# A change to a kernel

A Trainium2 kernel in Tile for eight cores. Each change is traced through the code before it is run; then its result is given, and at the end why.

## The inputs

From the reference program:

~~~python
kernel_name = 'mk_adj_preln_d1_adj_512_c73bf2'
_drawn_inputs = setup_float32
def setup_float32(seed: int = 0):
    np.random.seed(seed)
    _w = jnp.asarray
    def _rec_inputs():
        import jax
        import jax.numpy as jnp
        _gk = jax.random.key(0)
        x = -0.0002928 + 1 * jax.random.normal(jax.random.fold_in(_gk, 1), (16, 1024, 512), jnp.float32)
        _w = (1.0 + jnp.arange(1024, dtype=jnp.float32)) ** -0.5
        _w = _w / _w.mean()
        _pij = jnp.clip(0.0078125 * _w[:, None] * _w[None, :], 0.0, 1.0)
        _a = jax.random.uniform(jax.random.fold_in(_gk, 2), (1024, 1024)) < _pij
        _a = jnp.logical_or(_a, jnp.eye(1024, dtype=bool))
        _af = _a.astype(jnp.float32)
        adj = _af
        return x, adj
    x, adj = _rec_inputs()
    def _L0_gnn_setup():
        import jax, jax.numpy as jnp
        import numpy as np
        B, N, D = (4, 2048, 512)
        H, HD = (8, 64)
        key = jax.random.key(0)
        ks = jax.random.split(key, 6)
        x = jax.random.normal(ks[0], (B, N, D), dtype=jnp.float32)
        adj = (jax.random.uniform(ks[1], (N, N)) < 0.1).astype(jnp.float32)
        adj = jnp.maximum(adj, jnp.eye(N, dtype=jnp.float32))
        s = 0.02
        Wq = jax.random.normal(ks[2], (D, H * HD), dtype=jnp.float32) * s
        Wk = jax.random.normal(ks[3], (D, H * HD), dtype=jnp.float32) * s
        Wv = jax.random.normal(ks[4], (D, H * HD), dtype=jnp.float32) * s
        bq = jnp.zeros((H * HD,), dtype=jnp.float32)
        bk = jnp.zeros((H * HD,), dtype=jnp.float32)
        bv = jnp.zeros((H * HD,), dtype=jnp.float32)
        return {'x': x, 'adj': adj, 'Wq': Wq, 'bq': bq, 'Wk': Wk, 'bk': bk, 'Wv': Wv, 'bv': bv}
    _L0_gnn_all = _L0_gnn_setup()
    _L0_gnn_in = {k: v for k, v in _L0_gnn_all.items() if k in ('Wq', 'bq', 'Wk', 'bk', 'Wv', 'bv', )}
    del _L0_gnn_all
    return {
        "x": x,
        "adj": adj,
        "L0_gnn_Wq": _L0_gnn_in["Wq"],
        "L0_gnn_bq": _L0_gnn_in["bq"],
        "L0_gnn_Wk": _L0_gnn_in["Wk"],
        "L0_gnn_bk": _L0_gnn_in["bk"],
        "L0_gnn_Wv": _L0_gnn_in["Wv"],
        "L0_gnn_bv": _L0_gnn_in["bv"],
    }
def setup_float32(seed=0):
    import zlib
    import numpy as np
    out = dict(_drawn_inputs(seed))
    spreads = {'L0_gnn_bq': (0.0, 0.8), 'L0_gnn_bk': (0.0, 0.8), 'L0_gnn_bv': (0.0, 0.1)}
    factors = {'L0_gnn_Wq': 7.476, 'L0_gnn_Wk': 6.99}
    for name, (base, spread) in spreads.items():
        noise = np.random.default_rng([zlib.crc32(name.encode()), seed]).standard_normal(out[name].shape)
        drawn = base * np.exp(spread * noise) if base else spread * noise
        out[name] = jnp.asarray(drawn.astype(out[name].dtype))
    for name, factor in factors.items():
        out[name] = (out[name] * factor).astype(out[name].dtype)
    return out
def setup_inputs():
    return {k: jnp.asarray(v).astype(jnp.bfloat16) for k, v in setup_float32(0).items()}
~~~

## The kernel

This version passes the check below.

~~~python
import concourse.bass as bass
import concourse.tile as tile
from concourse import mybir
from concourse.masks import make_identity
from concourse.libnrt import PhysicalAddress, get_dma_mask_from_physical, logical_to_physical_core_id
ACT = mybir.ActivationFunctionType
ALU = mybir.AluOpType
BF = mybir.dt.bfloat16
F32 = mybir.dt.float32
ET = mybir.EngineType
def input_shard_spec():
    return {}
def kernel(tc, ins, outs):
    nc = tc.nc
    units = [(0, hp, qh * 512, 512) for hp in range(4) for qh in range(2)]
    units += [(1, hp, qh * 512, 512) for qh in range(2) for hp in (0, 1)]
    units += [(1, 2, 0, 512), (1, 3, 0, 256), (1, 3, 256, 256)]
    units += [(1, hp, q0, 256) for q0 in (512, 768) for hp in (2, 3)]
    steps = [(u, i) for u, unit in enumerate(units) for i in range(unit[3] // 128)]
    first_step = [steps.index((u, 0)) for u in range(len(units))]
    pieces = [
        (0, range(0, 8), 0, 256),
        (0, range(0, 8), 256, 256),
        (1, range(0, 4), 0, 256),
        (1, range(4, 8), 0, 256),
        (1, range(0, 2), 256, 256),
        (1, range(2, 4), 256, 256),
        (1, range(4, 6), 256, 256),
        (1, range(6, 7), 256, 256),
        (1, range(7, 8), 256, 256),
    ]
    place = []
    for b, hp, q0, qn in units:
        own = range(q0 // 128, (q0 + qn) // 128)
        hits = []
        for c, (pb, ts, c0, cn) in enumerate(pieces):
            both = [t for t in own if t in ts]
            if pb == b and both and c0 <= hp * 128 < c0 + cn:
                hits.append((c, both[0] - own[0], len(both), both[0] - ts[0], hp * 128 - c0))
        place.append(hits)
    order = [(c, u) for u, hits in enumerate(place) for c, *_ in hits]
    opens = {c: min(u for d, u in order if d == c) for c in range(len(pieces))}
    closes = {c: max(u for d, u in order if d == c) for c in range(len(pieces))}
    with tc.sbuf_pool(name="flags", bufs=1) as fp:
        flags = fp.tile([128, 8], F32, name="flags")
        need = fp.tile([1, 1], mybir.dt.int32, name="need")
        fast_path(tc, ins, outs, units, steps, first_step, pieces, place, opens, closes, flags, need)
        bad = nc.values_load(need[0:1, 0:1], min_val=0, max_val=1)
        with tc.If(bad != 0):
            exact_path(tc, ins, outs)
def fast_path(tc, ins, outs, units, steps, first_step, pieces, place, opens, closes, flags, need):
    nc = tc.nc
    x, adj = ins["x"], ins["adj"]
    wq, wk, wv = ins["L0_gnn_Wq"], ins["L0_gnn_Wk"], ins["L0_gnn_Wv"]
    bq, bk, bv = ins["L0_gnn_bq"], ins["L0_gnn_bk"], ins["L0_gnn_bv"]
    out = outs[0]
    G, npieces = len(steps), len(pieces)
    with (
        tc.sbuf_pool(name="const", bufs=1) as cp,
        tc.sbuf_pool(name="work", bufs=1) as wp,
        tc.psum_pool(name="ps", bufs=1) as pp,
    ):
        lands = [
            nc.dram_tensor(f"land{c}", [8, 128, len(ts) * cn], BF, kind="Internal")[:]
            for c, (_, ts, _, cn) in enumerate(pieces[:4])
        ]
        xs = cp.tile([128, 16, 512], BF, name="xs")
        wq_s = cp.tile([128, 4, 512], BF, name="wq_s")
        wk_s = cp.tile([128, 4, 512], BF, name="wk_s")
        wv_s = cp.tile([128, 4, 512], BF, name="wv_s")
        bqk = cp.tile([128, 2, 4], BF, name="bqk")
        bv_s = cp.tile([128, 512], BF, name="bv_s")
        ident = cp.tile([128, 128], BF, name="ident")
        neghalf = cp.tile([128, 4], F32, name="neghalf")
        bqk32 = cp.tile([128, 2, 4], F32, name="bqk32")
        hT = [cp.tile([128, 8, 4, 128], BF, name=f"hT{b}") for b in range(2)]
        hn0 = cp.tile([128, 8, 512], BF, name="hn0")
        hn1 = cp.tile([128, 8, 512], BF, name="hn1")
        land4 = cp.tile([128, 8, 512], BF, name="land4")
        QT = [cp.tile([128, 4, 1024], BF, name=f"QT{b}") for b in range(2)]
        KT = [cp.tile([128, 4, 1024], BF, name=f"KT{b}") for b in range(2)]
        V = [cp.tile([128, 8, 8, 65], BF, name=f"V{b}") for b in range(2)]
        maskT = cp.tile([128, 8, 1024], BF, name="maskT")
        sum_all = cp.tile([128, 128], F32, name="sum_all")
        mv = cp.tile([128, 16, 2], F32, name="mv")
        rstd = cp.tile([128, 16], F32, name="rstd")
        lands = [a.rearrange("r p f -> p r f") for a in lands]
        lands += [land4[:], hT[0][:].rearrange("p t d q -> p t (d q)"), hn1[:]]
        lands += [hn0[:, 4 * k : 4 * k + 4, :].rearrange("p t (h f) -> p (t h) f", h=2) for k in range(2)]
        pid = nc.sync.partition_id()
        xv = x.rearrange("b (t p) d -> p (b t) d", p=128)[:, bass.ds(pid * 16, 16), :]
        wqv = wq.rearrange("(k p) n -> p k n", p=128)
        nc.scalar.dma_start(out=wq_s[:, 0:2, :], in_=wqv[:, 0:2, :])
        for t in range(4):
            nc.sync.dma_start(out=xs[:, t, :], in_=xv[:, t, :])
        nc.scalar.dma_start(out=wq_s[:, 2:4, :], in_=wqv[:, 2:4, :])
        nc.sync.dma_start(out=wk_s[:], in_=wk.rearrange("(k p) n -> p k n", p=128))
        nc.sync.dma_start(out=xs[:, 4:6, :], in_=xv[:, 4:6, :])
        nc.sync.dma_start(out=xs[:, 6:8, :], in_=xv[:, 6:8, :])
        nc.sync.dma_start(out=wv_s[:], in_=wv.rearrange("(k p) n -> p k n", p=128))
        nc.sync.dma_start_transpose(out=maskT[:, :, 0:512], in_=adj[0:512, :])
        nc.sync.dma_start_transpose(out=maskT[:, :, 512:1024], in_=adj[512:1024, :])
        for t in range(8, 16, 4):
            nc.sync.dma_start(out=xs[:, t : t + 4, :], in_=xv[:, t : t + 4, :])
        warm = cp.tile([128, 512], BF, name="warm")
        nc.vector.memset(warm[:], 0.0)
        nc.vector.memset(flags[:], 1.0)
        with tc.manual_schedule(engines={ET.Pool}):
            make_identity(nc, ident[:])
            nc.gpsimd.memset(neghalf[:], -0.5)
            with nc.allow_non_contiguous_dma("bias"):
                nc.gpsimd.dma_start(out=bqk[:, 0, :], in_=bq.rearrange("(h p) -> p h", p=128))
                nc.gpsimd.dma_start(out=bqk[:, 1, :], in_=bk.rearrange("(h p) -> p h", p=128))
        def ln_stats(ts):
            sts = []
            for n, t in enumerate(ts):
                st = wp.tile([128, 6], F32, name="st", bufs=4)
                sts.append(st)
                nc.vector.bn_stats(out=st[:], in_=xs[:, t, :])
                if n:
                    nc.vector.bn_aggr(out=mv[:, t - 1, :], in_=sts[n - 1][:])
            nc.vector.bn_aggr(out=mv[:, ts[-1], :], in_=sts[-1][:])
        def ln_rstd(ts):
            r, n = rstd[:, ts[0] : ts[-1] + 1], len(ts)
            nc.gpsimd.tensor_scalar(
                out=r, in0=mv[:, ts[0] : ts[-1] + 1, 1], scalar1=1e-5, scalar2=1.0, op0=ALU.add, op1=ALU.mult
            )
            nc.gpsimd.tensor_tensor(out=r, in0=r, in1=neghalf[:, :n], op=ALU.pow)
        def psum(tag, shape, dt):
            return pp.tile(shape, dt, name="f_" + tag, tag="S" if tag == "S" else "FP", bufs=3 if tag == "S" else 2)
        def ln_norm(t, hn):
            nc.vector.tensor_scalar(
                out=hn, in0=xs[:, t, :], scalar1=mv[:, t, 0:1], scalar2=rstd[:, t : t + 1],
                op0=ALU.subtract, op1=ALU.mult,
            )
        def ln_turn(tag, t, hn, eng):
            ps = psum(tag, [128, 4, 128], BF)
            for d in range(4):
                nc.tensor.transpose(ps[:, d, :], hn[:, d * 128 : (d + 1) * 128], ident[:])
            relu(hT[0][:, t, :, :], ps[:], eng)
        def relu(dst, src, eng):
            if eng:
                nc.scalar.activation(dst, src, ACT.Relu)
            else:
                nc.vector.tensor_scalar(out=dst, in0=src, scalar1=0.0, scalar2=None, op0=ALU.max)
        def qk_tile(ps, which, t):
            w = wq_s if which == 0 else wk_s
            for d in range(4):
                nc.tensor.matmul(
                    ps[:, t * 128 : (t + 1) * 128], lhsT=w[:, d, 0:128], rhs=hT[0][:, t, d, :],
                    start=(t == 0 and d == 0), stop=(t == 3 and d == 3), skip_group_check=True,
                )
        def mask_ne(half, k0, n):
            m = maskT[:, k0 : k0 + n, half * 512 : (half + 1) * 512]
            nc.vector.tensor_scalar(out=m, in0=m, scalar1=0.0, scalar2=None, op0=ALU.not_equal)
        def bias_residual(t):
            nc.gpsimd.tensor_tensor(out=xs[:, t, :], in0=xs[:, t, :], in1=bv_s[:], op=ALU.add)
        def f_qk(tag, b, which, hp, half, eng=0):
            w = wq_s if which == 0 else wk_s
            ps = psum(tag, [128, 512], F32)
            for d in range(4):
                nc.tensor.matmul(
                    ps[:], lhsT=w[:, d, hp * 128 : (hp + 1) * 128], rhs=hT[b][:, 4 * half : 4 * half + 4, d, :],
                    start=(d == 0), stop=(d == 3),
                )
                if d == 1:
                    yield
            qk_out(ps, b, which, hp, half, eng)
        def qk_out(ps, b, which, hp, half, eng):
            dsl = (QT[b] if which == 0 else KT[b])[:, hp, half * 512 : (half + 1) * 512]
            if eng:
                nc.scalar.activation(dsl, ps[:], ACT.Identity, bias=bqk32[:, which, hp : hp + 1])
            else:
                nc.vector.tensor_scalar(
                    out=dsl, in0=ps[:], scalar1=bqk32[:, which, hp : hp + 1], scalar2=None, op0=ALU.add
                )
        def v_mms(ps, b, kt, ds=range(4)):
            for d in ds:
                nc.tensor.matmul(ps, lhsT=hT[b][:, kt, d, :], rhs=wv_s[:, d, :], start=(d == 0), stop=(d == 3))
        def v_out(ps, b, kt, eng):
            src = ps.rearrange("p (h d) -> p h d", h=8)
            if eng:
                nc.scalar.activation(V[b][:, kt, :, 0:64], src, ACT.Copy)
            else:
                nc.vector.tensor_copy(V[b][:, kt, :, 0:64], src)
        def f_v(tag, b, kt, eng=0):
            ps = psum(tag, [128, 512], F32)
            v_mms(ps[:], b, kt, (0, 1))
            yield
            v_mms(ps[:], b, kt, (2, 3))
            v_out(ps[:], b, kt, eng)
        P, pvt = {}, {}
        def s_step(g):
            u, i = steps[g]
            b, hp, q0, qn = units[u]
            P[(u, i)] = wp.tile([128, 2, 2, 512], BF, name="P", bufs=13)
            tiles = []
            n = 512 // qn
            for r in range(2):
                ps = psum("S", [128, 2, 512], F32)
                for k in range(n):
                    kt = (2 * i + r) * n + k
                    for j in range(2):
                        nc.tensor.matmul(
                            ps[:, j, k * qn : (k + 1) * qn],
                            lhsT=KT[b][64 * j : 64 * j + 64, hp, kt * 128 : (kt + 1) * 128],
                            rhs=QT[b][64 * j : 64 * j + 64, hp, q0 : q0 + qn],
                            start=(k == 0), stop=(k == n - 1), skip_group_check=True,
                        )
                tiles.append(ps)
            return tiles
        def exp_step(g, tiles, r):
            nc.scalar.activation(P[steps[g]][:, r, :, :], tiles[r][:], ACT.Exp, scale=0.125)
        def s_exp(g):
            tiles = s_step(g)
            for r in range(2):
                exp_step(g, tiles, r)
        def mask_half(g, r, rows=slice(0, 256), heads=range(2), eng=None):
            u, i = steps[g]
            b, hp, q0, qn = units[u]
            k0, n = (2 * i + r) * 2, rows.stop - rows.start
            h0, nh = heads[0], len(heads)
            m = maskT[:, k0 : k0 + 2, q0 + rows.start : q0 + rows.stop].unsqueeze(1).broadcast_to([128, nh, 2, n])
            p = P[(u, i)][:, r, h0 : h0 + nh].rearrange("p j (k q) -> p j k q", k=2)[:, :, :, rows]
            (eng or nc.vector).tensor_tensor(out=p, in0=p, in1=m, op=ALU.mult)
        def mask_step(g):
            u, i = steps[g]
            b, hp, q0, qn = units[u]
            Pt = P[(u, i)]
            if qn == 512:
                m = maskT[:, 2 * i : 2 * i + 2, q0 : q0 + qn].unsqueeze(2).broadcast_to([128, 2, 2, 512])
                nc.vector.tensor_tensor(out=Pt[:], in0=Pt[:], in1=m, op=ALU.mult)
                return
            if g == G - 1:
                mask_half(g, 0)
                for k in range(2):
                    mask_half(g, 1, slice(128 * k, 128 * k + 128))
            elif g >= G - 6:
                mask_half(g, 0)
                mask_half(g, 1, heads=[0])
                mask_half(g, 1, heads=[1], eng=nc.gpsimd)
            else:
                mask_half(g, 0)
                mask_half(g, 1)
        def pv_step(n, tag):
            u, i = steps[n]
            b, hp, q0, qn = units[u]
            if qn == 512:
                j, half = divmod(i, 2)
                work = [(kt, j) for kt in range(4 * half, 4 * half + 4)]
                begin, end = half == 0, half == 1
            else:
                work = [(kt, j) for kt in range(4 * i, 4 * i + 4) for j in range(2)]
                begin, end = i == 0, i == 1
            if u == len(units) - 1:
                if begin:
                    pvt[u] = [psum("S", [128, 2, 65], F32) for _ in range(2)]
                for qt in range(2):
                    for m, (kt, j) in enumerate(work):
                        nc.tensor.matmul(
                            pvt[u][qt][:, j, :],
                            lhsT=P[(u, kt // 4)][:, kt // 2 % 2, j, kt % 2 * 256 + qt * 128 : kt % 2 * 256 + (qt + 1) * 128],
                            rhs=V[b][:, kt, 2 * hp + j, :], start=(begin and m == 0), stop=(end and m == len(work) - 1),
                            skip_group_check=True,
                        )
                    if end:
                        last_half(pvt[u][qt], qt)
                return
            if begin:
                pvt[u] = psum(tag, [128, 4, 65], F32)
            pv, w, nq = pvt[u], 512 // qn, qn // 128
            for m, (kt, j) in enumerate(work):
                Pt, r, k = P[(u, kt // (2 * w))], kt // w % 2, kt % w
                for qt in range(nq):
                    nc.tensor.matmul(
                        pv[:, qt if w == 1 else j * nq + qt, :],
                        lhsT=Pt[:, r, j, k * qn + qt * 128 : k * qn + (qt + 1) * 128],
                        rhs=V[b][:, kt, 2 * hp + j, :],
                        start=(begin and m == 0 and qt == 0), stop=(end and m == len(work) - 1 and qt == nq - 1),
                        skip_group_check=True,
                    )
            if end:
                epilogue(u, j if qn == 512 else None)
        tmps, stages, nrec = {}, {}, [0]
        def epilogue(u, j):
            b, hp, q0, qn = units[u]
            pv, nq = pvt[u], qn // 128
            if not j:
                tmps[u] = wp.tile([128, nq, 128], BF, name=f"tmp{nq}", bufs=2)
            tmp = tmps[u]
            sums = sum_all[:, nrec[0] : nrec[0] + 4]
            nrec[0] += 4
            nc.vector.tensor_scalar(out=sums, in0=pv[:, :, 64], scalar1=2.0**-110, scalar2=None, op0=ALU.max)
            rec = wp.tile([128, 4], F32, name="rec", bufs=2)
            nc.vector.reciprocal(out=rec[:], in_=sums)
            dst = tmp[:].rearrange("p t (j d) -> p j t d", j=2) if j is None else tmp[:, :, 64 * j : 64 * j + 64]
            src, rb = pv[:, :, 0:64], rec[:].unsqueeze(2).broadcast_to([128, 4, 64])
            if j is None:
                src, rb = (a.rearrange("p (j t) d -> p j t d", j=2) for a in (src, rb))
            nc.vector.tensor_tensor(out=dst, in0=src, in1=rb, op=ALU.mult)
            if j != 0:
                t0 = b * 8 + q0 // 128
                for c, r0, n, s0, c0 in place[u]:
                    nc.gpsimd.tensor_tensor(
                        out=stage(u, c)[:, s0 : s0 + n, c0 : c0 + 128], in0=tmp[:, r0 : r0 + n, :],
                        in1=xs[:, t0 + r0 : t0 + r0 + n, hp * 128 : (hp + 1) * 128], op=ALU.add,
                    )
                    if u == closes[c]:
                        send(c)
        def stage(u, c):
            if u == opens[c]:
                _, ts, _, cn = pieces[c]
                stages[c] = wp.tile([128, len(ts), cn], BF, name=f"stg{len(ts)}", bufs=3 if len(ts) == 2 else 2)
            return stages[c]
        def last_half(pv, k):
            b, hp, q0, _ = units[-1]
            c, r0, _, _, c0 = place[-1][k]
            sums = sum_all[:, nrec[0] : nrec[0] + 2]
            nrec[0] += 2
            nc.vector.tensor_scalar(out=sums, in0=pv[:, :, 64], scalar1=2.0**-110, scalar2=None, op0=ALU.max)
            rec = wp.tile([128, 2], F32, name="rec2", bufs=2)
            nc.vector.reciprocal(out=rec[:], in_=sums)
            t, d0 = b * 8 + q0 // 128 + r0, hp * 128
            for j in range(2):
                nc.vector.scalar_tensor_tensor(
                    out=stages[c][:, 0, c0 + 64 * j : c0 + 64 * j + 64], in0=pv[:, j, 0:64], scalar=rec[:, j : j + 1],
                    in1=xs[:, t, d0 + 64 * j : d0 + 64 * j + 64], op0=ALU.mult, op1=ALU.add,
                )
            send(c)
        outv = out.rearrange("(r b) (t p) d -> p r b t d", b=2, p=128)
        def engines8(ps, pd):
            mask = get_dma_mask_from_physical(ps, pd)
            picked = [e for e in range(16) if mask >> e & 1][-8:]
            return sum(1 << e for e in picked)
        def send(c):
            b, ts, c0, cn = pieces[c]
            n = len(ts)
            cols = slice(c0, c0 + cn)
            last = c == npieces - 1
            for arm in tc.SwitchCoreId([ET.Pool, ET.SP] + ([ET.Activation] if last else [])):
                rank = arm.logical % 8
                if rank == 0:
                    if c == 0:
                        cc.wait_entry_barrier(synchronizes=lands + [flags[:]])
                    nc.sync.dma_start(out=outv[:, 0, b, ts[0] : ts[-1] + 1, cols], in_=stages[c][:])
                    cc.wait_inc(cc.sems[c], 56, acquire=[lands[c]])
                    landv = lands[c].rearrange("p r (t d) -> p r t d", t=n)
                    for t in range(n):
                        (nc.scalar if last and t % 2 else nc.sync).dma_start(
                            out=outv[:, 1:8, b, ts[t], cols], in_=landv[:, 1:8, t, :]
                        )
                else:
                    dst = logical_to_physical_core_id(arm.logical - rank, arm.node_id_4, trn_type="TRN2")
                    pa = PhysicalAddress.from_phys(dst, node_id=arm.node_id_4)
                    cc.remote_dma(
                        lands[c][:, rank, :], stages[c][:].rearrange("p t d -> p (t d)"), remote_sem=cc.sems[c],
                        pid=pa.pnc, routing_id=pa.rid, dma_engine_mask=engines8(arm.pa.phys, dst),
                    )
        proj, seen = [], set()
        for u, (b, hp, q0, qn) in enumerate(units):
            g0, qh = first_step[u], q0 // 512
            for key, due in (((b, 0, hp, qh), g0 - 1), ((b, 1, hp, 0), g0 - 1), ((b, 1, hp, 1), g0 + (1 if qn == 512 else 0))):
                if key not in seen and u:
                    proj.append((due, f_qk) + key)
                seen.add(key)
        proj.insert(0, (1, f_qk, 0, 1, 0, 1))
        for b in range(2):
            for kt in range(0 if b else 2, 8):
                proj.append((32 * b + 7.5 + (0.7 if kt > 3 else 0), f_v, b, kt))
        proj.sort(key=lambda p: p[0])
        proj = proj[1:]
        plan = {g: [[], []] for g in range(G + 3)}
        nf = 0
        for g in range(2, G):
            want = 3 * (g - 1) if g <= 8 else 21 + 1.52 * (g - 8) if g <= 40 else 69.64 + 1.1 * (g - 40)
            if g <= 8:
                take = max(0, int(want) - nf)
            elif nf % 2:
                take = 1
            else:
                take = 2 if want >= nf + 1.5 else int(want >= nf + 0.5)
            take = min(take, 2 * len(proj) - nf)
            plan[g][0] += range(nf, nf + take)
            nf += take
        for n in range(G):
            plan[n + 8 - sum(n >= m for m in (33, 39, 45, 51, 57, 59))][1].append(n)
        active = [None]
        on_act = set()
        for g in range(2, G):
            for n in plan[g][0]:
                if n % 2 and n // 2 % 2:
                    on_act.add(n // 2)
        def do_fill(g, n):
            _, fn, *args = proj[n // 2]
            if n % 2 == 0:
                tag = "PV" if g < 8 and n // 2 % 2 else "F"
                active[0] = fn(tag, *args, int(n // 2 in on_act))
                next(active[0])
            else:
                for _ in active[0]:
                    pass
        def do_pv(n):
            pv_step(n, "F" if n >= G - 8 and steps[n][0] % 2 else "PV")
        def safe(dst, c0, c1):
            r = sum_all[:, c0:c1]
            lo = wp.tile([128, c1 - c0], F32, name=f"lo{c0}")
            nc.vector.tensor_scalar(out=lo[:], in0=r, scalar1=2.0**-100, scalar2=None, op0=ALU.is_ge)
            nc.vector.scalar_tensor_tensor(out=lo[:], in0=r, scalar=2.0**100, in1=lo[:], op0=ALU.is_le, op1=ALU.mult)
            nc.vector.tensor_reduce(out=dst, in_=lo[:], axis=mybir.AxisListType.X, op=ALU.min)
        def whole(gen):
            for _ in gen:
                pass
        def bn(t):
            st = wp.tile([128, 6], F32, name="st", bufs=4)
            nc.vector.bn_stats(out=st[:], in_=xs[:, t, :])
            return st
        def aggr(t, st):
            nc.vector.bn_aggr(out=mv[:, t, :], in_=st[:])
        with tc.manual_schedule(engines={ET.PE, ET.Activation, ET.DVE, ET.Pool}):
            wps = psum("F", [128, 512], F32)
            for n in range(21):
                nc.tensor.matmul(wps[:], lhsT=warm[:, 0:128], rhs=warm[:], start=True, stop=True)
            ln_stats([0, 1])
            ln_stats([2, 3])
            ln_rstd([0, 1])
            nc.gpsimd.tensor_copy(bqk32[:], bqk[:])
            ln_rstd([2, 3])
            nc.gpsimd.dma_start(out=bv_s[:], in_=bv.rearrange("(o n) -> o n", o=1).broadcast_to([128, 512]))
            hns = [hn0[:, t, :] for t in range(8)]
            for t in range(4):
                ln_norm(t, hns[t])
            qps = psum("F", [128, 512], F32)
            kps = psum("PV", [128, 512], F32)
            for t in range(3):
                ln_turn("S", t, hns[t], int(t < 2))
            qk_tile(qps, 0, 0)
            qk_tile(kps, 1, 0)
            ln_turn("S", 3, hns[3], 0)
            for t in range(1, 4):
                qk_tile(qps, 0, t)
                qk_tile(kps, 1, t)
            qk_out(qps, 0, 0, 0, 0, 1)
            qk_out(kps, 0, 1, 0, 0, 1)
            ln_stats([4, 5])
            ln_rstd([4, 5])
            ln_stats([6, 7])
            ln_rstd([6, 7])
            for b in range(2):
                nc.gpsimd.memset(V[b][:, :, :, 64:65], 1.0)
            s_exp(0)
            s_exp(1)
            def turn2(tag, t):
                ps = psum(tag, [128, 2, 4, 128], BF)
                for r in range(2):
                    for d in range(4):
                        nc.tensor.transpose(ps[:, r, d, :], hns[t + r][:, d * 128 : (d + 1) * 128], ident[:])
                return ps
            for t in range(4, 8):
                ln_norm(t, hns[t])
            ps45 = turn2("F", 4)
            ps67 = turn2("PV", 6)
            relu(hT[0][:, 4:6, :, :], ps45[:], 0)
            relu(hT[0][:, 6:8, :, :], ps67[:], 0)
            vps = psum("S", [128, 2, 512], F32)
            v_mms(vps[:, 0, :], 0, 0)
            v_out(vps[:, 0, :], 0, 0, 1)
            whole(f_qk("F", 0, 1, 0, 1, 0))
            v_mms(vps[:, 1, :], 0, 1)
            v_out(vps[:, 1, :], 0, 1, 1)
            mask_ne(0, 0, 8)
            mask_step(0)
            cc = None
            for g in range(2, G + 1):
                fills, pvs = plan[g]
                if g < G:
                    tiles = s_step(g)
                    exp_step(g, tiles, 0)
                odd = bool(fills) and fills[0] % 2 == 1
                if g <= 8:
                    first = fills[:1]
                else:
                    first = fills if odd or len(fills) == 2 else []
                if odd:
                    mask_step(g - 1)
                    do_fill(g, first[0])
                if g < G:
                    exp_step(g, tiles, 1)
                if not odd:
                    if g < G:
                        mask_step(g - 1)
                    for n in first:
                        do_fill(g, n)
                if g == G - 1:
                    mask_step(g)
                for n in pvs:
                    do_pv(n)
                for n in fills[len(first) :]:
                    do_fill(g, n)
                if g in (2, 13):
                    for t in range(4):
                        bias_residual(t + (4 if g > 2 else 0))
                if g == 4:
                    mask_ne(1, 0, 8)
                if 4 <= g < 12:
                    ln_stats([g + 4])
                    if g % 2:
                        ln_rstd([g + 3, g + 4])
                        for t in (g + 3, g + 4):
                            h = hn1[:, t - 8, :]
                            nc.gpsimd.tensor_scalar(
                                out=h, in0=xs[:, t, :], scalar1=mv[:, t, 0:1], scalar2=rstd[:, t : t + 1],
                                op0=ALU.subtract, op1=ALU.mult,
                            )
                            nc.gpsimd.tensor_scalar(out=h, in0=h, scalar1=0.0, scalar2=None, op0=ALU.max)
                if g in (8, 12):
                    t0 = g - 8
                    nc.sync.dma_start_transpose(
                        out=hT[1][:, t0 : t0 + 4, :, :].rearrange("p t d q -> p (t d) q"),
                        in_=hn1[:, t0 : t0 + 4, :].rearrange("p t d -> p (t d)"),
                    )
                if 16 <= g < 24:
                    bias_residual(g - 8)
                if g == 21:
                    ctx = tc.collective(replica_groups=[list(range(8))], shared_outs=lands + [flags[:]], sems=npieces + 1)
                    cc = ctx.__enter__()
            flags_mine = cp.tile([128, 2], F32, name="flags_mine")
            for g in range(G + 1, G + 3):
                for n in plan[g][1]:
                    do_pv(n)
                if g == G + 1:
                    safe(flags_mine[:, 0:1], 0, 120)
            safe(flags_mine[:, 1:2], 120, 128)
            mine = cp.tile([128, 1], F32, name="mine")
            nc.vector.tensor_tensor(out=mine[:], in0=flags_mine[:, 0:1], in1=flags_mine[:, 1:2], op=ALU.mult)
            for arm in tc.SwitchCoreId([ET.Pool]):
                rank = arm.logical % 8
                if rank == 0:
                    cc.wait_inc(cc.sems[npieces], 56, acquire=[flags[:]])
                    nc.gpsimd.tensor_copy(flags[:, 0:1], mine[:])
                else:
                    dst = logical_to_physical_core_id(arm.logical - rank, arm.node_id_4, trn_type="TRN2")
                    pa = PhysicalAddress.from_phys(dst, node_id=arm.node_id_4)
                    cc.remote_dma(
                        flags[:, rank : rank + 1], mine[:], remote_sem=cc.sems[npieces],
                        pid=pa.pnc, routing_id=pa.rid, dma_engine_mask=engines8(arm.pa.phys, dst),
                    )
            worst = cp.tile([128, 1], F32, name="worst")
            nc.vector.tensor_reduce(out=worst[:], in_=flags[:], axis=mybir.AxisListType.X, op=ALU.min)
            ones = cp.tile([128, 1], F32, name="ones")
            nc.vector.memset(ones[:], 1.0)
            nps = psum("F", [1, 1], F32)
            nc.tensor.matmul(nps[:], lhsT=worst[:], rhs=ones[:], start=True, stop=True)
            nc.vector.tensor_scalar(out=need[:], in0=nps[:], scalar1=127.5, scalar2=None, op0=ALU.is_lt)
        ctx.__exit__(None, None, None)
def exact_path(tc, ins, outs):
    nc = tc.nc
    x, adj, out = ins["x"], ins["adj"], outs[0]
    with (
        tc.sbuf_pool(name="ex", bufs=1) as cp,
        tc.sbuf_pool(name="ew", bufs=2) as wp,
        tc.psum_pool(name="ep", bufs=1) as pp,
    ):
        ident = cp.tile([128, 128], F32, name="eident")
        make_identity(nc, ident[:])
        identb = cp.tile([128, 128], BF, name="eidentb")
        nc.vector.tensor_copy(identb[:], ident[:])
        neghalf = cp.tile([128, 8], F32, name="eneghalf")
        nc.vector.memset(neghalf[:], -0.5)
        w, bias = [], []
        for k in "qkv":
            wb = cp.tile([128, 4, 512], BF, name=f"ewb{k}")
            nc.sync.dma_start(out=wb[:], in_=ins[f"L0_gnn_W{k}"].rearrange("(k p) n -> p k n", p=128))
            wf = cp.tile([128, 4, 512], F32, name=f"ew{k}")
            nc.vector.tensor_copy(wf[:], wb[:])
            w.append(wf)
            bb = cp.tile([128, 512], BF, name=f"eb{k}")
            nc.sync.dma_start(
                out=bb[:], in_=ins[f"L0_gnn_b{k}"].rearrange("(o n) -> o n", o=1).broadcast_to([128, 512])
            )
            bias.append(bb)
        adj_s = cp.tile([128, 8, 1024], BF, name="eadj")
        nc.sync.dma_start(out=adj_s[:], in_=adj.rearrange("(t p) k -> p t k", p=128))
        hidden = cp.tile([128, 8, 1024], F32, name="ehidden")
        nc.vector.tensor_scalar(
            out=hidden[:], in0=adj_s[:], scalar1=0.0, scalar2=-1.0e9, op0=ALU.is_equal, op1=ALU.mult
        )
        with tc.For_i(0, 16, 1) as b:
            xb = cp.tile([128, 8, 512], BF, name="exb")
            xd = x[bass.ds(b, 1), :, :].rearrange("o (t p) d -> p (o t) d", p=128)
            od = out[bass.ds(b, 1), :, :].rearrange("o (t p) d -> p (o t) d", p=128)
            nc.sync.dma_start(out=xb[:], in_=xd)
            hT = cp.tile([128, 4, 128], F32, name="ehT")
            QKT = [cp.tile([128, 4, 1024], F32, name=f"eT{i}") for i in range(2)]
            V = cp.tile([128, 8, 512], BF, name="eV")
            res = cp.tile([128, 8, 512], BF, name="eres")
            def flip(src, dst):
                ps = pp.tile([128, 4, 128], F32, name="etp")
                for d in range(4):
                    nc.tensor.transpose(ps[:, d, :], src[:, d * 128 : (d + 1) * 128], ident[:])
                nc.vector.tensor_copy(dst, ps[:])
            def row(a, t):
                return a[:, bass.ds(t, 1), :].rearrange("p o d -> p (o d)")
            with tc.For_i(0, 8, 1) as t:
                xt = row(xb, t)
                st = wp.tile([128, 6], F32, name="est")
                mv = wp.tile([128, 2], F32, name="emv")
                nc.vector.bn_stats(out=st[:], in_=xt)
                nc.vector.bn_aggr(out=mv[:], in_=st[:])
                r = wp.tile([128, 1], F32, name="er")
                nc.gpsimd.tensor_scalar(out=r[:], in0=mv[:, 1:2], scalar1=1e-5, scalar2=1.0, op0=ALU.add, op1=ALU.mult)
                nc.gpsimd.tensor_tensor(out=r[:], in0=r[:], in1=neghalf[:, 0:1], op=ALU.pow)
                h = wp.tile([128, 512], F32, name="eh")
                nc.vector.tensor_scalar(
                    out=h[:], in0=xt, scalar1=mv[:, 0:1], scalar2=r[:], op0=ALU.subtract, op1=ALU.mult
                )
                nc.vector.tensor_scalar(out=h[:], in0=h[:], scalar1=0.0, scalar2=None, op0=ALU.max)
                flip(h, hT[:])
                for i in range(3):
                    ps = pp.tile([128, 512], F32, name="eps")
                    for d in range(4):
                        nc.tensor.matmul(ps[:], lhsT=hT[:, d, :], rhs=w[i][:, d, :], start=(d == 0), stop=(d == 3))
                    if i == 2:
                        nc.vector.tensor_tensor(out=row(V, t), in0=ps[:], in1=bias[i][:], op=ALU.add)
                    else:
                        y = wp.tile([128, 512], F32, name="ey")
                        nc.vector.tensor_tensor(out=y[:], in0=ps[:], in1=bias[i][:], op=ALU.add)
                        flip(y, QKT[i][:, :, bass.ds(t * 128, 128)])
            with tc.For_i(0, 8, 1) as t:
                hid, xt, res_t = row(hidden, t), row(xb, t), row(res, t)
                with tc.For_i(0, 4, 1) as hp:
                    qh = wp.tile([128, 128], F32, name="eqh")
                    nc.vector.tensor_copy(qh[:], QKT[0][:, bass.ds(hp, 1), bass.ds(t * 128, 128)].rearrange("p o q -> p (o q)"))
                    kh = wp.tile([128, 1024], F32, name="ekh")
                    nc.vector.tensor_copy(kh[:], row(QKT[1], hp))
                    for j in range(2):
                        rows, cols = slice(64 * j, 64 * j + 64), bass.ds(hp * 128 + 64 * j, 64)
                        ps = pp.tile([128, 2, 512], F32, name="esc")
                        for half in range(2):
                            nc.tensor.matmul(
                                ps[:, half, :], lhsT=qh[rows, :], rhs=kh[rows, half * 512 : (half + 1) * 512],
                                start=True, stop=True,
                            )
                        sc = wp.tile([128, 1024], F32, name="es")
                        nc.vector.scalar_tensor_tensor(
                            out=sc[:], in0=ps[:].rearrange("p a b -> p (a b)"), scalar=0.125, in1=hid,
                            op0=ALU.mult, op1=ALU.add,
                        )
                        m = wp.tile([128, 1], F32, name="em")
                        nc.vector.tensor_reduce(out=m[:], in_=sc[:], axis=mybir.AxisListType.X, op=ALU.max)
                        nc.vector.tensor_scalar(out=m[:], in0=m[:], scalar1=-1.0, scalar2=None, op0=ALU.mult)
                        p = wp.tile([128, 1024], BF, name="ep")
                        total = wp.tile([128, 1], F32, name="etot")
                        nc.scalar.activation(p[:], sc[:], ACT.Exp, bias=m[:], accum_out=total[:])
                        pT = wp.tile([128, 8, 128], BF, name="epT")
                        pps = pp.tile([128, 8, 128], BF, name="epp")
                        for k in range(8):
                            nc.tensor.transpose(pps[:, k, :], p[:, k * 128 : (k + 1) * 128], identb[:])
                        nc.vector.tensor_copy(pT[:], pps[:])
                        ops = pp.tile([128, 64], F32, name="eo")
                        for k in range(8):
                            nc.tensor.matmul(ops[:], lhsT=pT[:, k, :], rhs=V[:, k, cols], start=(k == 0), stop=(k == 7))
                        nc.vector.reciprocal(out=total[:], in_=total[:])
                        nc.vector.scalar_tensor_tensor(
                            out=res_t[:, cols], in0=ops[:], scalar=total[:, 0:1], in1=xt[:, cols],
                            op0=ALU.mult, op1=ALU.add,
                        )
            nc.sync.dma_start(out=od, in_=res[:])
~~~

## The check

Each version is built for the chip and then run in the instruction-level simulator with its race detector on. The run must end, and the outputs must be finite and agree with the reference within bounds. A version can fail by a data race, a semaphore race, a deadlock, NaN or inf, wrong values, a read of memory that it has not written, or a refusal by the build. The simulator fills memory that was never written with NaN and refuses most reads of bytes that still belong to an earlier tile. Tile gives a tile its slot at its first write; tiles of one tag take their slots in the order in which the code first writes them, while other ready work may be reordered; a deadlock over slots is found when the kernel is built.

## Change 1, to the kernel above

~~~diff
--- before.py
+++ after.py
@@ -388,7 +388,7 @@
         on_act = set()
         for g in range(2, G):
             for n in plan[g][0]:
-                if n % 2 and n // 2 % 2:
+                if n % 2 and (n // 2 % 2 or 9 <= g < 18):
                     on_act.add(n // 2)
         def do_fill(g, n):
             _, fn, *args = proj[n // 2]
@@ -501,19 +501,19 @@
                         bias_residual(t + (4 if g > 2 else 0))
                 if g == 4:
                     mask_ne(1, 0, 8)
-                if 4 <= g < 12:
-                    ln_stats([g + 4])
-                    if g % 2:
-                        ln_rstd([g + 3, g + 4])
-                        for t in (g + 3, g + 4):
-                            h = hn1[:, t - 8, :]
-                            nc.gpsimd.tensor_scalar(
-                                out=h, in0=xs[:, t, :], scalar1=mv[:, t, 0:1], scalar2=rstd[:, t : t + 1],
-                                op0=ALU.subtract, op1=ALU.mult,
-                            )
-                            nc.gpsimd.tensor_scalar(out=h, in0=h, scalar1=0.0, scalar2=None, op0=ALU.max)
-                if g in (8, 12):
-                    t0 = g - 8
+                if g in (4, 5, 7, 8, 10, 11, 13, 14):
+                    t = 8 + (g - 4) * 2 // 3
+                    ln_stats([t])
+                    if t % 2:
+                        ln_rstd([t - 1, t])
+                if g in (6, 9, 12, 15):
+                    for t in (2 * (g // 3) + 4, 2 * (g // 3) + 5):
+                        ln_norm(t, hn1[:, t - 8, :])
+                    for t in (2 * (g // 3) + 4, 2 * (g // 3) + 5):
+                        h = hn1[:, t - 8, :]
+                        nc.gpsimd.tensor_scalar(out=h, in0=h, scalar1=0.0, scalar2=None, op0=ALU.max)
+                if g in (9, 15):
+                    t0 = 4 if g > 9 else 0
                     nc.sync.dma_start_transpose(
                         out=hT[1][:, t0 : t0 + 4, :, :].rearrange("p t d q -> p (t d) q"),
                         in_=hn1[:, t0 : t0 + 4, :].rearrange("p t d -> p (t d)"),
~~~

### Trace

1. The diff, hunk by hunk.
 - Hunk 1: the `on_act` condition gains `or 9 <= g < 18`. More second-half fills get `eng=1`, so `qk_out` and `v_out` run on ScalarE. PSUM tag `FP` and tiles `QT`, `KT`, `V` are touched.
 - Hunk 2a: the statistics of batch 1 move to `g in (4, 5, 7, 8, 10, 11, 13, 14)` with `t = 8 + (g - 4) * 2 // 3`. This touches `st` (4 slots), `mv[:, t, :]`, and `rstd` through `ln_rstd([t - 1, t])` under `if t % 2`.
 - Hunk 2b: at g = 6, 9, 12, 15 the normalisation goes to `ln_norm` (VectorE), with the max left on GpSimd. It reads `xs`, `mv`, `rstd` and writes `hn1`.
 - Hunk 2c: the DMA transposes move from g = 8, 12 to g = 9, 15, from `hn1` into `hT[1]`.

2. Hunk 1. `eng=1` makes `qk_out` run `nc.scalar.activation(dsl, ps[:], ACT.Identity, bias=bqk32[...])`, and `v_out` an `ACT.Copy` into bf16 SBUF. Both forms already run in this kernel, in `qk_out(qps, 0, 0, 0, 0, 1)` and `v_out(vps[:, 0, :], 0, 0, 1)`. `on_act` is filled before `do_fill` is first called, and it is keyed by `n // 2` at the odd (second) half, while `do_fill` reads it at the even half. Each key is therefore settled before use. PSUM source and SBUF destination are legal for ScalarE. ScalarE program order stays consistent: the evacuation follows its matmuls on PE, and the next `exp_step` waits only on matmuls issued earlier. No cycle forms.

3. Hunk 2c, order and range. The transposes cover `t0 = 4 if g > 9 else 0`. At g = 9, t0 = 0, so it reads `hn1[:, 0:4]`, tiles 8 to 11. At g = 15, t0 = 4, tiles 12 to 15. Hunk 2b computes the tiles: g = 6 gives 2·2+4 = 8 and 9; g = 9 gives 10 and 11; g = 12 gives 12 and 13; g = 15 gives 14 and 15. All four tiles of each half are written in `hn1` earlier in the same or a previous trip, and the transpose is traced after them, so Tile orders the read after the write.

4. Does any batch-1 projection read `hT[1]` before g = 15? The batch-0 entries of `proj` are: Q for hp 0, qh 1 (one); Q and K, both halves, for hp 1 to 3 (twelve); V for kt 2 to 7 (six). The inserted `(1, f_qk, 0, 1, 0, 1)` has the lowest due and is dropped by `proj = proj[1:]`. That leaves 19 entries, 38 half-fills. By g = 15, `want` is 21 + 1.52·7 = 31.64, below 38. At g = 19 it is 37.7. So batch 1 starts near g = 19 or 20, after the transposes are traced. This place holds.

5. Later users of `hn1` and `hT[0]` as landing buffers: `tc.collective(...)` opens at g = 21, after the g = 15 transpose. Tile sees `lands` in `shared_outs`. Nothing in the move crosses g = 21.

6. Hunk 2a, run by hand. Python gives `*` and `//` the same precedence, left to right, so `(g - 4) * 2 // 3` is `((g - 4) * 2) // 3`.
 - g = 4: 0 // 3 = 0, t = 8.
 - g = 5: 2 // 3 = 0, t = 8.
 - g = 7: 6 // 3 = 2, t = 10.
 - g = 8: 8 // 3 = 2, t = 10.
 - g = 10: 12 // 3 = 4, t = 12.
 - g = 11: 14 // 3 = 4, t = 12.
 - g = 13: 18 // 3 = 6, t = 14.
 - g = 14: 20 // 3 = 6, t = 14.
 The expected odd tiles 9, 11, 13, 15 never appear. Each even tile is done twice.

7. Consequence for `ln_rstd`. The guard is `if t % 2:`, and t is 8, 8, 10, 10, 12, 12, 14, 14. It is false on all eight trips, so `ln_rstd([t - 1, t])` is never called here. Is there another writer of `rstd[:, 8:16]`? The remaining calls are `ln_rstd([0, 1])`, `([2, 3])`, `([4, 5])`, `([6, 7])`, which write columns 0 to 7. No memset of `rstd` is printed. The helpers `bn` and `aggr` are defined but not called. So columns 8 to 15 of `rstd` have no writer, and columns 9, 11, 13, 15 of `mv` have none either, since `ln_stats([t])` writes only `mv[:, ts[-1], :]`.

8. The first read of those bytes. At g = 6, `ln_norm(8, hn1[:, 0, :])` issues a VectorE `tensor_scalar` with `scalar1=mv[:, 8, 0:1]`, written at g = 4, and `scalar2=rstd[:, 8:9]`, never written. The tile `rstd` itself has a slot, because `ln_rstd([0, 1])` wrote part of it, so the build has no slot to miss. `cp` has bufs=1 and `rstd` a name of its own, so the bytes belong to this tile and hold only the simulator's fill. The next call, `ln_norm(9, ...)`, also reads the unwritten `mv[:, 9, 0:1]`.

9. Could the values be harmless? A pointer scalar is read per partition and enters the multiply; by the Trainium skill's VectorE scalar-operand page it is converted on load like a stream element. With the fill at NaN, all 512 columns of `hn1[:, 0, :]` become NaN. The GpSimd max with 0.0 follows; the Trainium skill does not say what that max makes of NaN. Either way the read has already happened, on every schedule.

10. Remaining places. `st` tiles: four slots, one per call, released after `bn_aggr`. The duplicate `bn_aggr` into `mv[:, 8, :]` at g = 5 is VectorE after VectorE, ordered by Tile. `ln_norm` writes bf16 `hn1` from SBUF inputs, legal for VectorE. GpSimd's max reads `hn1` after VectorE wrote it, a tracked dependency. No new race or slot cycle appears.

11. Weighing. The scheduling moves and the extra ScalarE evacuations hold. The floor division yields only even tiles, so half the statistics and all of batch 1's `rstd` are missing. The read of `rstd[:, 8:9]` at g = 6 is certain and comes first. NaN in `hn1` would be its consequence, so E is the neighbouring label; the cause met first is a read of memory that was never written. The forecast is a failure of that kind.

Verdict before the run: it reads memory that it has not written, or goes out of bounds (chance of passing: 2 in 100).

### Result

The version read memory that it had not written, or went out of bounds.

~~~text
concourse.bass_interp.WorkerFailure: Worker process crashed during simulation: 1 (exit code 1), 2 (exit code 1), 3 (exit code 1), 4 (exit code 1), 5 (exit code 1), 6 (exit code 1), 7 (exit code 1), 8 (exit code 1)
Worker 1 raised RuntimeError: Attempt to read data for sbuf tensor rstd_131 (id: 31) accessed memory that's uninitialized
(The other workers' errors are in this exception's `raised`, and on stderr.)
~~~

## Trying a fix

Steps 6 to 8 found this fault: the message's sbuf tensor `rstd_131` is `rstd`, whose columns 8 to 15 get no writer because `t` is always even. The repair must yield 8 to 15 once each; correcting the formula keeps the new schedule and also supplies odd `mv` tiles.

~~~diff
--- before.py
+++ after.py
@@ -503,5 +503,5 @@
                     mask_ne(1, 0, 8)
                 if g in (4, 5, 7, 8, 10, 11, 13, 14):
-                    t = 8 + (g - 4) * 2 // 3
+                    t = 8 + ((g - 4) * 2 + 1) // 3
                     ln_stats([t])
                     if t % 2:
~~~

The numerators become 1, 3, 7, 9, 13, 15, 19, 21, so `t` runs through 8 to 15. `ln_rstd` then runs at g = 5, 8, 11 and 14, each before the `ln_norm` pair that reads it, and both transposes follow their four tiles. No tile or slot is added. The remaining risk is a fault in the moved normalisation or the extra ScalarE fills that the crash hid; their order and operands look sound, so a pass is likely. Chance of passing: 92 in 100.

The patched version passed the check.

The run confirms that the reindexed statistics give every batch-1 tile its `mv` and `rstd` columns. The patch cures the fault, keeps the whole change and adds no order. The moved normalisation, the later transposes and the extra ScalarE fills passed together in the simulator, none of them alone, and the patched version was not run on a chip. No other printed line needs mending.

## Why change 1 failed

The rule comes from the check: a version may not read memory that it has not written. Before the change, the unbroken range `4 <= g < 12` with `ln_stats([g + 4])` visited each of tiles 8 to 15 once, and every odd g closed a pair with `ln_rstd`.

The result on a chip would be at risk (not run): the code would scale batch 1, and centre its odd tiles, by whatever those bytes hold. `exact_path` recomputes only if the softmax sums leave the range tested in `safe`, so finite garbage can go out.

The trace in hindsight. The forecast before the first run was right. Step 6 decided it by evaluating the index at all eight trips, and steps 7 and 8 followed it to the unwritten column and its first read. Step 4's count holds on recount: 13 projections and 6 V tiles make 19 entries, 38 halves, and 31.64 at g = 15 stays below that. The second gap, the unwritten odd columns of `mv`, is closed in the patched version by the same line. The passing run bears out steps 2 to 5 in the simulator only, since the lines they treat stand unchanged in the patched version. It bears out step 10 in the same way, except for the duplicate `bn_aggr` into `mv[:, 8, :]`, which the patched version does not issue.

To carry over. When a change replaces a loop index by an integer formula, evaluate it at every listed trip and check that each tile index that is read later occurs and that a parity guard on it fires for each pair. Then find a writer for each column the later reads use.
